# A change to a kernel

A Trainium2 kernel in raw Bass. Each change is traced through the code before it is run; then its result is given, and at the end why.

## The inputs

From the reference program:

~~~python
kernel_name = 'mk_gnn_preln_d2_gnn_r8_db41d7'
~~~

The reference program's inputs, by name, type and shape:

~~~text
x: float32 [6250, 256]
src: int32 [100000]
dst: int32 [100000]
edge_type_16: int32 [100000]
L0_gnn_Wf: float32 [16, 256, 256]
L0_gnn_Wb: float32 [16, 256, 256]
L0_gnn_loop_weight: float32 [256, 256]
L0_gnn_forward_bias: float32 [256]
L0_gnn_backward_bias: float32 [256]
L0_gnn_self_bias: float32 [256]
L1_gnn_W: float32 [256, 256]
L1_gnn_att_src: float32 [8, 32]
L1_gnn_att_dst: float32 [8, 32]
L1_gnn_bias: float32 [256]
~~~

## The kernel

This version passes the check below. Parts that the changes do not touch are left out, as marked.

~~~python
from contextlib import ExitStack
import concourse.bass as bass
from concourse import mybir
F32 = mybir.dt.float32
F16 = mybir.dt.float16
BF16 = mybir.dt.bfloat16
I16 = mybir.dt.int16
I32 = mybir.dt.int32
ALU = mybir.AluOpType
ACT = mybir.ActivationFunctionType
AX = mybir.AxisListType
P = 128
# ... lines 13 to 16 left out
class Link:
    def __init__(self, eng, sem):
        self.eng, self.sem, self.base, self.k = eng, sem, 0, 0
    def loop(self, i, per):
        self.start, self.per = self.base + self.k, per
        self.base = self.start + i * per
        self.k = 0
    def end_loop(self, n):
        assert self.k == self.per, (self.k, self.per)
        self.base, self.k = self.start + n * self.per, 0
    def __call__(self, ins, wait=True):
        ins.then_inc(self.sem, 1)
        self.k += 1
        if wait:
            self.eng.wait_ge(self.sem, self.base + self.k)
def build(nc, x, src, dst, typ, wf, wb, wloop, bf, bb, bself, w1, att_src, att_dst, b1, out):
    N, D = x.shape
    H, F_HEAD = att_src.shape
    R = wf.shape[0]
    E = src.shape[0]
    NB = -(-N // P)
    HALF = 8
# ... lines 39 to 44 stand in the diff
    TQ = T // 16
    IT2 = T // 16
    ARENA = 85120 // 4
    WREG = max(R * 2 * D, NB * D, 2 * T * H)
    SB = 7
    assert NB % SB == 0
    OB = 8
    OG = (NB - 1) // OB
    FULL = E // P
    REST = E - FULL * P
    with ExitStack() as ctx:
        def sb(name, shape, dt):
            return ctx.enter_context(nc.sbuf_tensor(name, shape, dt))
        def sem(name):
            return ctx.enter_context(nc.semaphore(name))
        bank = [ctx.enter_context(nc.psum_tensor(f"bank{i}", [P, 512], F32)) for i in range(8)]
        iota_row = sb("iota_row", [P, T], F16)
        iota_part = sb("iota_part", [P, 1], F32)
        ident16 = sb("ident16", [P, P], F16)
        ident32 = sb("ident32", [P, P], F32)
# ... lines 65 to 70 stand in the diff
            size = {F32: 4, I32: 4, F16: 2, BF16: 2}[dt]
            n = 1
            for d in shape:
                n *= d
            words = -(-n * size // 4)
            assert at % 4 == 0 and at // 4 + words <= ARENA, (at, words)
            v = arena[:, at // 4:at // 4 + words]
            if dt != F32:
                v = v.bitcast(dt)
            v = v[:, 0:n]
            if len(shape) == 2:
                v = v.rearrange("p (a b) -> p a b", b=shape[1])
            if len(shape) == 3:
                v = v.rearrange("p (a b c) -> p a b c", b=shape[1], c=shape[2])
            return v, at + 4 * words
        col, at = carve(0, [3, TG * P], I32)
        sort_at = at
# ... lines 88 to 95 stand in the diff
        oloc, at = carve(at, [STEP, P], F16)
        oblk, at = carve(at, [STEP, NB], F16)
        olocT16, at = carve(at, [STEP, P], F16)
        olocT32, at = carve(at, [STEP, P], F32)
        oblkT_all, at = carve(at, [STEP, P], F16)
        oblkT = oblkT_all[0:64]
# ... lines 102 to 113 stand in the diff
        ckb, at = carve(at, [T], F32)
        sort_end = at
        accf, at = carve(0, [NB * (D + H)], F32)
        rows, at = carve(at, [16, D + H], F32)
        acc0 = accf[:, 0:NB * D]
        oh, at = carve(at, [16, P], F32)
        ohT, at = carve(at, [16, P], F32)
        segmax, at1 = carve(0, [TQ * P], F32)
        locT, at1 = carve(at1, [TQ * P], F16)
# ... lines 123 to 127 left out
        wrel = wreg[:, 0:R * 2 * D].rearrange("p (r c o) -> p r c o", c=2, o=D)
# ... lines 129 to 134 left out
        sblk = [sb(f"sblk{s}", [P, T], I16) for s in range(2)]
        deg = [sb(f"deg{s}", [P, NB], F32) for s in range(2)]
        inv = [sb(f"inv{s}", [P, NB], F32) for s in range(2)]
# ... lines 138 to 144 left out
        minus1 = sb("minus1", [P, 1], F32)
        xin = sb("xin", [P, D], F32)
        xh = sb("xh", [P, D], F32)
        hT = sb("hT", [P, 2, P], F32)
        stage = sb("stage", [P, 2, 4 * D], F32)
# ... lines 150 to 173 left out
        hTd = scratch("hTd", (NB * P, 2 * P))
# ... lines 175 to 184 left out
        dv = sem("dv")
        a_oh = sem("a_oh")
        a_used = sem("a_used")
# ... lines 188 to 190 left out
        s_oh = sem("s_oh")
        s_tr = sem("s_tr")
        s_trcopied = sem("s_trcopied")
        s_c = sem("s_c")
        s_h = sem("s_h")
        s_g = sem("s_g")
        s_eq = sem("s_eq")
        s_rk = sem("s_rk")
        s_pos = sem("s_pos")
        p_oh = sem("p_oh")
# ... lines 201 to 206 left out
        w_in = sem("w_in")
        wb_in = sem("wb_in")
# ... lines 209 to 218 left out
        hT_in = sem("hT_in")
        loop_psum = sem("loop_psum")
        self_ready = sem("self_ready")
        self_out = sem("self_out")
# ... lines 223 to 229 stand in the diff
        oh_ready = sem("oh_ready")
        agg_done = sem("agg_done")
        acc_free = sem("acc_free")
# ... lines 233 to 270 left out
        pace = sem("pace")
# ... lines 272 to 274 left out
        w_all = sem("w_all")
# ... lines 276 to 280 left out
        gathered = [sem(f"gathered{u}") for u in range(16)]
        stage_sem = [[sem(f"table_out{s}_{j}") for j in range(2)] for s in range(2)]
# ... lines 283 to 289 left out
        def _(sp):
# ... lines 291 to 310 left out
            sp.dma_start(wrel, wf.rearrange("r (c i) o -> i r c o", i=P)).then_inc(w_in, 16)
            def table_rows(s, it):
                rows_of = table[s].rearrange("(n r) d -> n (r d)", r=R)
                for j in range(4):
                    sp.wait_ge(rel_copied, 8 * (s * NB + it) + 2 * (j + 1))
                    sp.dma_start(rows_of[bass.ds(it * P, P), j * 4 * D:(j + 1) * 4 * D], stage[:, j % 2, :]).then_inc(stage_sem[s][j % 2], 16)
            with sp.Fori(0, NB) as it:
                sp.wait_ge(xin_used, it + 1)
                sp.dma_start(xin[:, :], xpad[bass.ds(it * P, P), :]).then_inc(xin_in, 16)
                sp.wait_ge(hT_ready, it + 1)
                sp.dma_start(hTd[bass.ds(it * P, P), :], hT[:, :, :].rearrange("p c n -> p (c n)")).then_inc(hT_out, 16)
# ... lines 322 to 337 stand in the diff
                sp.wait_ge(n_grow, it + 1)
                sp.dma_start(gtab[bass.ds(it * P, P), :], grow[:, 0:D + H]).then_inc(n_out, 16)
                sp.dma_start(stab[bass.ds(it * P, P), :], grow[:, D:D + H]).then_inc(n_out, 16)
# ... lines 341 to 350 left out
        def _(pool):
            link = Link(pool, consts)
            pool.iota(iota_row[:, :], pattern=[[1, T]], base=0, channel_multiplier=0, allow_small_or_imprecise_dtypes=True).then_inc(consts, 1)
            pool.iota(iota_part[:, :], pattern=[[0, 1]], base=0, channel_multiplier=1, allow_small_or_imprecise_dtypes=True).then_inc(consts, 1)
            link.base = 2
            link(pool.memset(ident16[:, :], 0.0))
            link(pool.affine_select(out=ident16[:, :], in_=ident16[:, :], compare_op=ALU.not_equal, fill=1.0, base=0, pattern=[[-1, P]], channel_multiplier=1))
# ... lines 358 to 368 stand in the diff
                    for h in range(2):
                        half = 2 * (k * IT2 + it) + h
                        pool.wait_ge(free, half + 1)
                        pool.sem_inc(pace, 1)
                        pool.tensor_copy(idxst[:, h, :], idx[:, bass.ds(it * 16 + h * HALF, HALF)]).then_inc(idx_copied, 1)
                        pool.wait_ge(idx_copied, half + 1)
                        pool.sem_inc(pace, 1)
# ... lines 376 to 381 stand in the diff
                    pool.wait_ge(stage_sem[s][q], 16 * (2 * NB + 1))
                gather(s, table[s], lambda u: rows[:, u, 0:D], sidx[s], rows_free)
            pool.wait_ge(n_out, 32 * NB + 32)
            pool.wait_ge(idx_ready, 1)
# ... lines 386 to 392 stand in the diff
                act.wait_ge(col_psum, n + 1)
                nc.scalar.copy(col[:, n // TG, (n % TG) * P:(n % TG + 1) * P], bank[n % 2][:, 0:P]).then_inc(col_taken, 1)
            act.wait_ge(var_ready, 1)
            nc.scalar.activation(rstd[:, :], mv[:, :, 1], ACT.Sqrt, bias=eps[:, 0:1]).then_inc(std_ready, 1)
            act.wait_ge(consts, NCONST)
            act.sem_inc(hT_out, 16)
# ... lines 399 to 432 stand in the diff
            with act.Fori(0, NB) as it:
                act.wait_ge(n_T, it + 1)
                nc.scalar.activation(hT[:, :, :], bank[0][:, 0:2 * P].rearrange("p (c n) -> p c n", n=P), ACT.Relu).then_inc(n_hT, 1)
                act.wait_ge(n_out, 32 * (it + 1))
                act.sem_inc(pace, 1)
                act.wait_ge(n_psum, it + 1)
                nc.scalar.copy(grow[:, :], bank[1][:, 0:D + 2 * H]).then_inc(n_grow, 1)
            with act.Fori(0, IT2) as it:
                for h in range(2):
                    for u in range(h * HALF, (h + 1) * HALF):
                        act.wait_ge(gathered[u], 16 * (2 * IT2 + it + 1))
# ... lines 444 to 459 left out
            with act.Fori(0, IT2) as it:
# ... lines 461 to 466 left out
                for h in range(2):
                    for u in range(h * HALF, (h + 1) * HALF):
                        act.wait_ge(gathered[u], 16 * (3 * IT2 + it + 1))
                    act.sem_inc(pace, 1)
                    nc.scalar.copy(rows[:, h * HALF:(h + 1) * HALF, D:D + H], score[:, h * HALF:(h + 1) * HALF, :]).then_inc(weights_in, 1)
        @block.tensor
        def _(pe):
            pe.wait_ge(consts, NCONST)
            pe.wait_ge(nat_ready, 1)
            for n in range(NG):
                if n >= 2:
# ... lines 478 to 483 stand in the diff
                if s:
                    pe.wait_ge(p_taken, s)
                nc.tensor.matmul(bank[6][:, 0:NB], zero16[:, 0:P], zero16[:, 0:NB], start=True, stop=False)
# ... lines 487 to 493 stand in the diff
                nc.tensor.matmul(bank[6][:, 0:NB], zero16[:, 0:P], zero16[:, 0:NB], start=False, stop=True).then_inc(a_done, 1)
# ... lines 495 to 563 stand in the diff
                        mm.then_inc(p_used, 1)
                for c in range(2):
# ... lines 566 to 584 stand in the diff
                    mm = nc.tensor.transpose(bank[0][:, c * P:(c + 1) * P], xh[:, c * P:(c + 1) * P], ident32[:, :])
                mm.then_inc(n_T, 1)
                pe.wait_ge(n_hT, it + 1)
                pe.wait_ge(n_used, it + 1)
                for c in range(2):
                    mm = nc.tensor.matmul(bank[1][:, 0:D + 2 * H], hT[:, c, :], w1x[:, c, :], start=(c == 0), stop=(c == 1))
                mm.then_inc(n_psum, 1)
            pe.wait_ge(gm_T, 1)
            nc.tensor.transpose(bank[2][0:H, 0:P], gmd[:, :], ident32[:, :]).then_inc(gm_mm, 1)
# ... lines 594 to 596 left out
            with pe.Fori(0, TQ) as q:
                pe.wait_ge(f_stage, q + 1)
                for j in range(2):
                    mm = nc.tensor.transpose(bank[0][:, j * P:(j + 1) * P], stg[:, j, :], ident32[:, :])
# ... lines 601 to 604 left out
            with pe.Fori(0, IT2) as it:
                for h in range(2):
                    pe.wait_ge(oh_ready, 16 * (2 * IT2 + it) + HALF * (h + 1))
                    for u in range(HALF):
                        mm = nc.tensor.matmul(bank[2 + h][:, u * H:(u + 1) * H], oh[:, h * HALF + u, :],
# ... lines 610 to 612 left out
            with pe.Fori(0, IT2) as it:
                for q in range(4):
# ... lines 615 to 617 left out
                    for u in range(4):
                        mm = nc.tensor.transpose(bank[q % 2][:, u * P:(u + 1) * P], oh[:, 4 * q + u, :], ident32[:, :])
                    mm.then_inc(l_T, 1)
                pe.wait_ge(l_ohT, 4 * it + 4)
                for u in range(16):
                    if u % HALF == 0:
                        blks = load_blocks(mybir.EngineType.PE, 0, it * 16 + u)
                    blk = blks[u % HALF]
                    mm = nc.tensor.matmul(bank[2][:, u * 2 * H:(u + 1) * 2 * H], ohT[:, u, :],
                                          tab2[:, bass.ds(blk * 2 * H, 2 * H)], start=True, stop=True)
                mm.then_inc(l_look, 1)
                for h in range(2):
# ... lines 630 to 636 stand in the diff
        @block.vector
        def _(dve):
            V = nc.vector
            link = Link(dve, dv)
            V.memset(nat[:, 1:3, :, :], 0).then_inc(dv, 1)
            link.base = 1
# ... lines 643 to 665 left out
            dve.wait_ge(w_all, 16 * 8)
            for c in range(2):
                for j in range(2):
                    link(V.tensor_tensor(xh[:, :], w1x[:, c, 0:D], att_rows[:, j, :], ALU.mult))
                    link(V.tensor_reduce(w1x[:, c, D + j * H:D + (j + 1) * H], xh[:, :].rearrange("p (h f) -> p h f", h=H), AX.X, ALU.add))
            dve.sem_inc(xin_used, 1)
            dve.sem_inc(self_out, 16)
            dve.wait_ge(consts, NCONST)
# ... lines 674 to 708 stand in the diff
                dve.wait_ge(b_tot, 2 * (s + 1))
                link(V.tensor_scalar(toti[:, :], bank[7][:, 0:NB], 127.0, None, ALU.add))
                link(V.tensor_scalar(toti[:, :], toti[:, :], 7, None, ALU.arith_shift_right))
                link(V.tensor_copy(tot[:, :], toti[:, :]))
# ... lines 713 to 743 stand in the diff
                            dve.sem_inc(xin_used, 1)
                            dve.wait_ge(loop_psum, it + 1)
                            V.scalar_tensor_tensor(selfst[:, :], bank[7][:, 0:D], 2.0, selfst[:, :], ALU.mult, ALU.add).then_inc(self_ready, 1)
                link.end_loop(ITS)
# ... lines 748 to 768 stand in the diff
                    link(V.tensor_scalar(sloc[s][:, cs], bank[c][:, 0:TH], -1.0, None, ALU.add))
                    link(V.tensor_copy(ckb[:, cs], bank[2 + c][:, 0:TH]))
                    link(V.scalar_tensor_tensor(sidx[s][:, cs], bank[4 + c][:, 0:TH], 1024.0, ckb[:, cs], ALU.mult, ALU.add))
                dve.sem_inc(p_taken, 1)
            for s in range(2):
                link(V.tensor_scalar(has[s][:, :], deg[s][:, :], 0.0, None, ALU.is_gt), wait=False)
                link(V.tensor_scalar(inv[s][:, :], deg[s][:, :], 1.0, None, ALU.max))
# ... lines 776 to 782 stand in the diff
            def blocks_of(s, t):
                return load_blocks(mybir.EngineType.DVE, s, t)
            dve.wait_ge(acc_in, 16)
            for s in range(2):
                with dve.Fori(0, IT2) as it:
                    for h in range(2):
                        dve.wait_ge(rows_free, 2 * (s * IT2 + it) + h + 1)
                        dve.sem_inc(pace, 1)
                        blks = blocks_of(s, it * 16 + h * HALF)
                        one_hots_ready(s, it, h)
                        for u in range(h * HALF, (h + 1) * HALF):
                            blk = blks[u % HALF]
# ... lines 795 to 803 stand in the diff
                for s in range(2):
                    a = acc0[:, bass.ds(b * D, D)]
                    link(V.scalar_tensor_tensor(a, bias_rows[:, 1 + s, :], has[s][:, bass.ds(b, 1)], a, ALU.mult, ALU.add))
            link.end_loop(NB)
# ... lines 808 to 877 left out
            with dve.Fori(0, IT2) as it:
# ... lines 879 to 889 left out
                def message(u):
                    dve.wait_ge(gathered[u], 16 * (3 * IT2 + it + 1))
                    r = rows[:, u, 0:D].rearrange("p (h f) -> p h f", h=H)
                    V.tensor_tensor(r, r, score[:, u, :].unsqueeze(2).to_broadcast([P, H, F_HEAD]), ALU.mult).then_inc(msg_ready, 1)
                def add(u, blk):
# ... lines 895 to 901 stand in the diff
                    for u in range(h * HALF, (h + 1) * HALF):
                        message(u)
                        if u % HALF >= 2:
                            add(u - 2, blks[u % HALF - 2])
# ... lines 906 to 912 stand in the diff
            link(V.reciprocal(rden[:, :, :], rden[:, :, :]))
            dve.wait_ge(x1_in, 16)
            groups = [(g * OB, OB) for g in range(OG)] + [(NB - 1, 1)]
            for b0, n in groups:
                for b in range(b0, b0 + n):
                    r = af[:, b, 0:D].rearrange("p (h f) -> p h f", h=H)
                    link(V.tensor_tensor(r, r, rden[:, b, :].unsqueeze(2).to_broadcast([P, H, F_HEAD]), ALU.mult), wait=False)
                    link(V.tensor_tensor(x_all[:, b, :], x_all[:, b, :], bias_rows[:, 3, :], ALU.add))
# ... lines 921 to 938 left out
~~~

## The check

Each version is built for the chip and then run in the instruction-level simulator with its race detector on. The run must end, and the outputs must be finite and agree with the reference within bounds. A version can fail by a data race, a semaphore race, a deadlock, NaN or inf, wrong values, a read of memory that it has not written, or a refusal by the build. The simulator fills memory that was never written with NaN and refuses most reads of bytes that still belong to an earlier tile.

## Change 1, to the kernel above

~~~diff
--- before.py
+++ after.py
@@ -39,6 +39,8 @@
     STEP = 2 * HALF
     ET = -(-E // (P * STEP)) * STEP
     ITS = ET // STEP
+    EC = ET + STEP
+    STEPS = 2 * ITS + 2
     TG = -(-ET // P)
     T = -(-(E // P + NB) // 16) * 16
     TH = T // 2
@@ -65,6 +67,7 @@
         before16 = sb("before16", [P, P], F16)
         above32 = sb("above32", [P, P], F32)
         ones32 = sb("ones32", [P, P], F32)
+        ones16 = sb("ones16", [P, P], F16)
         zero16 = sb("zero16", [P, 512], F16)
         arena = sb("arena", [P, ARENA], F32)
         def carve(at, shape, dt):
@@ -88,8 +91,8 @@
         nat, at = carve(at, [3, TG, P], I32)
         natf, at = carve(at, [3, TG, P], F32)
         at = sort_at
-        keyloc, at = carve(at, [ET], F32)
-        keyblk, at = carve(at, [ET], F32)
+        keyloc, at = carve(at, [EC], F32)
+        keyblk, at = carve(at, [EC], F32)
         pay, at = carve(at, [3, ET], F32)
         tmpi, at = carve(at, [2, ET], I32)
         posf, at = carve(at, [ET], F32)
@@ -102,12 +105,13 @@
         hist, at = carve(at, [STEP, NB], F32)
         gsel, at = carve(at, [HALF, NB], F32)
         gs, at = carve(at, [HALF], F32)
-        rk, at = carve(at, [STEP], F32)
-        junk, at = carve(at, [P], F16)
+        equal, at = carve(at, [HALF, P], F16)
+        blkT, at = carve(at, [T], F16)
         cnt, at = carve(at, [NB], F32)
         tot, at = carve(at, [NB], F32)
         toti, at = carve(at, [NB], I32)
         tend, at = carve(at, [NB], F32)
+        tendT, at = carve(at, [1], F32)
         ohi, at = carve(at, [4, T], F16)
         olo, at = carve(at, [4, 3 * P], F16)
         olo = olo.rearrange("p a (k e) -> p a k e", e=P)
@@ -223,7 +227,13 @@
         self_stored = sem("self_stored")
         rel_psum = sem("rel_psum")
         rel_copied = sem("rel_copied")
-        node_mm_done = sem("node_mm_done")
+        tend_ready = sem("tend_ready")
+        tend_psum = sem("tend_psum")
+        tend_cmp = sem("tend_cmp")
+        blk_psum = sem("blk_psum")
+        blk_taken = sem("blk_taken")
+        s_wide = sem("s_wide")
+        s_rank = sem("s_rank")
         acc_in = sem("acc_in")
         idx_copied = sem("idx_copied")
         rows_free = sem("rows_free")
@@ -322,16 +332,16 @@
                 sp.wait_ge(self_ready, it + 1)
                 sp.dma_start(xself[bass.ds(it * P, P), :], selfst[:, :]).then_inc(self_out, 16)
                 table_rows(0, it)
-            sp.wait_ge(node_mm_done, NB)
+            sp.wait_ge(rel_psum, 8 * NB)
             sp.dma_start(wrel, wb.rearrange("r (c i) o -> i r c o", i=P)).then_inc(wb_in, 16)
             sp.wait_ge(hT_out, 16 * (NB + 1))
-            with sp.Fori(0, NB) as it:
-                sp.wait_ge(node_mm_done, NB + it)
-                sp.dma_start(hT[:, :, :].rearrange("p c n -> p (c n)"), hTd[bass.ds(it * P, P), :]).then_inc(hT_in, 16)
-                table_rows(1, it)
             sp.wait_ge(p_taken, 2)
             sp.wait_ge(self_out, 16 * (NB + 1))
             sp.dma_start(acc0.rearrange("p (b d) -> p b d", d=D), xself.rearrange("(b p) d -> p b d", p=P)).then_inc(acc_in, 16)
+            with sp.Fori(0, NB) as it:
+                sp.wait_ge(rel_psum, 8 * (NB + it))
+                sp.dma_start(hT[:, :, :].rearrange("p c n -> p (c n)"), hTd[bass.ds(it * P, P), :]).then_inc(hT_in, 16)
+                table_rows(1, it)
             sp.wait_ge(x1_ready, 1)
             sp.dma_start(x1d.rearrange("(b p) d -> p b d", p=P), acc0.rearrange("p (b d) -> p b d", d=D)).then_inc(x1_out, 16)
             with sp.Fori(0, NB) as it:
@@ -358,11 +368,12 @@
             link(pool.memset(ident32[:, :], 0.0))
             link(pool.affine_select(out=ident32[:, :], in_=ident32[:, :], compare_op=ALU.not_equal, fill=1.0, base=0, pattern=[[-1, P]], channel_multiplier=1))
             link(pool.memset(before16[:, :], 0.0))
-            link(pool.affine_select(out=before16[:, :], in_=before16[:, :], compare_op=ALU.is_gt, fill=-1.0, base=0, pattern=[[-1, P]], channel_multiplier=1))
+            link(pool.affine_select(out=before16[:, :], in_=before16[:, :], compare_op=ALU.is_gt, fill=-1.0, base=0, pattern=[[1, P]], channel_multiplier=-1))
             link(pool.memset(above32[:, :], 1.0))
             link(pool.affine_select(out=above32[:, :], in_=above32[:, :], compare_op=ALU.is_gt, fill=0.0, base=0, pattern=[[1, P]], channel_multiplier=-1))
             link(pool.memset(ones32[:, :], 1.0))
             link(pool.memset(zero16[:, :], 0.0))
+            link(pool.memset(ones16[:, :], 1.0))
             link(pool.memset(oblkT[:, :, :], 0.0))
             def gather(k, from_table, to, idx, free):
                 with pool.Fori(0, IT2) as it:
@@ -376,6 +387,16 @@
                         for u in range(HALF):
                             pool.indirect_dma_start(to(h * HALF + u), None, from_table,
                                                     bass.IndirectOffsetOnAxis(idxst[:, h, u:u + 1], 0)).then_inc(gathered[h * HALF + u], 16)
+            for s in range(2):
+                def widen(n, h):
+                    pool.wait_ge(s_trcopied, 2 * (s * (STEPS - 1) + n) + 1)
+                    pool.sem_inc(pace, 1)
+                    hs = slice(h * HALF, (h + 1) * HALF)
+                    pool.tensor_copy(olocT32[:, hs, :], olocT16[:, hs, :]).then_inc(s_wide, 1)
+                widen(0, 0)
+                with pool.Fori(0, ITS) as it:
+                    widen(2 * it + 1, 1)
+                    widen(2 * it + 2, 0)
             pool.wait_ge(p_taken, 2)
             for s in range(2):
                 for q in range(2):
@@ -386,7 +407,7 @@
             gather(2, stab, lambda u: ast[:, u, :], sidx[0], rows_free)
             pool.wait_ge(b_stage, TQ)
             gather(3, gtab, lambda u: rows[:, u, :], sidx[0], rows_free)
-        NCONST = 13
+        NCONST = 14
         @block.scalar
         def _(act):
             for n in range(NG):
@@ -399,34 +420,40 @@
             for s in range(2):
                 for q in range(2):
                     act.sem_inc(stage_sem[s][q], 16)
+            def relation_rows(s, it, groups, b0):
+                for g in groups:
+                    n = 8 * (s * NB + it) + g
+                    if g % 2 == 0:
+                        act.wait_ge(stage_sem[s][g // 2 % 2], 16 * (2 * it + g // 4 + 1))
+                        act.sem_inc(pace, 1)
+                    act.wait_ge(rel_psum, n + 1)
+                    nc.scalar.copy(stage[:, g // 2 % 2, (g % 2) * 2 * D:(g % 2 + 1) * 2 * D], bank[b0 + g % 2][:, :]).then_inc(rel_copied, 1)
             for s in range(2):
-                def relation_rows(it, groups):
-                    for g in groups:
-                        n = 8 * (s * NB + it) + g
-                        if g % 2 == 0:
-                            act.wait_ge(stage_sem[s][g // 2 % 2], 16 * (2 * it + g // 4 + 1))
-                            act.sem_inc(pace, 1)
-                        act.wait_ge(rel_psum, n + 1)
-                        nc.scalar.copy(stage[:, g // 2 % 2, (g % 2) * 2 * D:(g % 2 + 1) * 2 * D], bank[6 + g % 2][:, :]).then_inc(rel_copied, 1)
+                def turned(n, h):
+                    hs = slice(h * HALF, (h + 1) * HALF)
+                    act.wait_ge(s_tr, s * (STEPS - 1) + n + 1)
+                    nc.scalar.copy(olocT16[:, hs, :], bank[0][:, :].bitcast(F16).rearrange("p (t e) -> p t e", e=P)).then_inc(s_trcopied, 1)
+                    nc.scalar.copy(oblkT[0:NB, hs, :], bank[1][0:NB, :].bitcast(F16).rearrange("p (t e) -> p t e", e=P)).then_inc(s_trcopied, 1)
+                if s:
+                    act.wait_ge(s_wide, STEPS - 1)
+                turned(0, 0)
                 with act.Fori(0, ITS) as it:
                     for h in range(2):
-                        step = 2 * (s * ITS + it) + h
-                        hs = slice(h * HALF, (h + 1) * HALF)
-                        act.wait_ge(s_tr, step + 1)
-                        t16 = bank[0][:, :].bitcast(F16).rearrange("p (t e) -> p t e", e=P)
-                        nc.scalar.copy(olocT16[:, hs, :], t16).then_inc(s_trcopied, 1)
-                        nc.scalar.copy(olocT32[:, hs, :], t16).then_inc(s_trcopied, 1)
-                        nc.scalar.copy(oblkT[0:NB, hs, :], bank[1][0:NB, :].bitcast(F16).rearrange("p (t e) -> p t e", e=P)).then_inc(s_trcopied, 1)
+                        n = 2 * it + h + 1
+                        act.wait_ge(s_eq, s * 2 * ITS + n)
+                        act.wait_ge(s_rank, s * 2 * ITS + n)
+                        for c in range(2):
+                            nc.scalar.activation(equal[:, 4 * c:4 * c + 4, :], bank[4 + c][:, :].rearrange("p (t e) -> p t e", e=P), ACT.Relu,
+                                                 bias=minus1[:, 0:1]).then_inc(s_rk, 1)
+                        turned(n, (h + 1) % 2)
                         if h == 0 and s == 0:
                             act.wait_ge(hT_out, 16 * (it + 1))
                             act.wait_ge(xT_psum, it + 1)
                             nc.scalar.activation(hT[:, :, :], bank[6][:, 0:2 * P].rearrange("p (c n) -> p c n", n=P), ACT.Relu).then_inc(hT_ready, 1)
-                        act.wait_ge(s_eq, step + 1)
-                        for u in range(HALF):
-                            nc.scalar.activation(junk, bank[4 + u // 4][:, (u % 4) * P:(u % 4 + 1) * P], ACT.Relu, bias=minus1[:, 0:1],
-                                                 accum_out=rk[:, h * HALF + u:h * HALF + u + 1]).then_inc(s_rk, 1)
-                            act.wait_ge(s_rk, step * HALF + u + 1)
-                        relation_rows(it, range(4 * h, 4 * h + 4))
+                        if s == 0:
+                            relation_rows(0, it, range(4 * h, 4 * h + 4), 6)
+            with act.Fori(0, NB) as it:
+                relation_rows(1, it, range(8), 0)
             act.wait_ge(var_ready, 2)
             nc.scalar.activation(rstd[:, :], mv[:, :, 1], ACT.Sqrt, bias=eps[:, 0:1]).then_inc(std_ready, 1)
             act.sem_inc(n_out, 32)
@@ -478,6 +505,14 @@
                     pe.wait_ge(col_taken, n - 1)
                 nc.tensor.transpose(bank[n % 2][:, 0:P], natf[:, n // TG, n % TG, :], ident32[:, :]).then_inc(col_psum, 1)
             pe.wait_ge(col_taken, NG)
+            def relations(s, it, groups, b0):
+                for g in groups:
+                    n = 8 * (s * NB + it) + g
+                    if g > 1 or s == 1:
+                        pe.wait_ge(rel_copied, n - 1)
+                    for c in range(2):
+                        mm = nc.tensor.matmul(bank[b0 + g % 2][:, :], hT[:, c, :], wrel[:, 2 * g:2 * g + 2, c, :], start=(c == 0), stop=(c == 1))
+                    mm.then_inc(rel_psum, 1)
             pe.sem_inc(a_used, 2)
             pe.sem_inc(p_used, 4)
             for s in range(2):
@@ -487,7 +522,7 @@
                 with pe.Fori(0, ITS) as it:
                     for h in range(2):
                         step = 2 * (s * ITS + it) + h
-                        pe.wait_ge(a_oh, step + 1)
+                        pe.wait_ge(a_oh, (HALF + 1) * (step + 1))
                         for u in range(h * HALF, h * HALF + HALF):
                             mm = nc.tensor.matmul(bank[6][:, 0:NB], oloc[:, u, :], oblk[:, u, :], start=False, stop=False)
                         mm.then_inc(a_used, 1)
@@ -495,69 +530,75 @@
                 pe.wait_ge(b_cnt, s + 1)
                 nc.tensor.matmul(bank[7][:, 0:NB], ones32[:, :], cnt[:, :], start=True, stop=True).then_inc(b_tot, 1)
                 nc.tensor.matmul(bank[7][:, 64:64 + NB], above32[:, :], cnt[:, :], start=True, stop=True).then_inc(b_tot, 1)
-                pe.wait_ge(w_in if s == 0 else wb_in, 16)
-                pe.wait_ge(w_all, 16 * 8)
-                def relations(it, groups):
-                    for g in groups:
-                        n = 8 * (s * NB + it) + g
-                        if g > 1:
-                            pe.wait_ge(rel_copied, n - 1)
-                        for c in range(2):
-                            mm = nc.tensor.matmul(bank[6 + g % 2][:, :], hT[:, c, :], wrel[:, 2 * g:2 * g + 2, c, :], start=(c == 0), stop=(c == 1))
-                        mm.then_inc(rel_psum, 1)
+                pe.wait_ge(tend_ready, s + 1)
+                nc.tensor.transpose(bank[4][0:NB, 0:P], tend[:, :], ident32[:, :]).then_inc(tend_psum, 1)
+                pe.wait_ge(tend_cmp, s + 1)
+                for c in range(2):
+                    mm = nc.tensor.matmul(bank[4 + c][:, 0:TH], ones16[0:NB - 1, :], blkT[0:NB - 1, c * TH:(c + 1) * TH], start=True, stop=True)
+                mm.then_inc(blk_psum, 1)
+                pe.wait_ge(blk_taken, 2 * (s + 1))
+                def turn(n, h):
+                    pe.wait_ge(s_oh, (HALF + 1) * (s * STEPS + n + 1))
+                    t16 = bank[0][:, :].bitcast(F16).rearrange("p (t e) -> p t e", e=P)
+                    b16 = bank[1][:, :].bitcast(F16).rearrange("p (t e) -> p t e", e=P)
+                    for u in range(HALF):
+                        nc.tensor.transpose(t16[:, u, :], oloc[:, h * HALF + u, :], ident16[:, :])
+                        mm = nc.tensor.transpose(b16[0:NB, u, :], oblk[:, h * HALF + u, :], ident16[:, :])
+                    mm.then_inc(s_tr, 1)
+                    for u in range(HALF):
+                        mm = nc.tensor.matmul(bank[2][:, u * NB:(u + 1) * NB], oloc[:, h * HALF + u, :], oblk[:, h * HALF + u, :], start=True, stop=True)
+                    mm.then_inc(s_c, 1)
+                turn(0, 0)
+                if s == 0:
+                    pe.wait_ge(w_in, 16)
+                    pe.wait_ge(w_all, 16 * 8)
+                    pe.sem_inc(s_rank, 1)
                 with pe.Fori(0, ITS) as it:
                     for h in range(2):
-                        step = 2 * (s * ITS + it) + h
-                        us = range(h * HALF, h * HALF + HALF)
-                        pe.wait_ge(s_oh, step + 1)
-                        t16 = bank[0][:, :].bitcast(F16).rearrange("p (t e) -> p t e", e=P)
-                        b16 = bank[1][:, :].bitcast(F16).rearrange("p (t e) -> p t e", e=P)
-                        for u in us:
-                            nc.tensor.transpose(t16[:, u % HALF, :], oloc[:, u, :], ident16[:, :])
-                            mm = nc.tensor.transpose(b16[0:NB, u % HALF, :], oblk[:, u, :], ident16[:, :])
-                        mm.then_inc(s_tr, 1)
-                        for u in us:
-                            q = u % HALF
-                            mm = nc.tensor.matmul(bank[2][:, q * NB:(q + 1) * NB], oloc[:, u, :], oblk[:, u, :], start=True, stop=True)
-                        mm.then_inc(s_c, 1)
+                        n = 2 * it + h + 1
+                        pe.wait_ge(s_trcopied, 2 * (s * (STEPS - 1) + n))
+                        for u in range(HALF):
+                            o = bank[4 + u // 4][:, (u % 4) * P:(u % 4 + 1) * P]
+                            q = h * HALF + u
+                            nc.tensor.matmul(o, olocT16[:, q, :], olocT16[:, q, :], start=True, stop=False)
+                            nc.tensor.matmul(o, oblkT[:, q, :], oblkT[:, q, :], start=False, stop=False)
+                            mm = nc.tensor.matmul(o, ident16[:, :], before16[:, :], start=False, stop=True)
+                        mm.then_inc(s_eq, 1)
+                        pe.wait_ge(s_h, HALF * (s * (STEPS - 1) + n))
+                        turn(n, (h + 1) % 2)
                         if h == 0 and s == 0:
                             pe.wait_ge(xh_ready, it + 1)
                             for c in range(2):
                                 mm = nc.tensor.transpose(bank[6][:, c * P:(c + 1) * P], xh[:, c * P:(c + 1) * P], ident32[:, :])
                             mm.then_inc(xT_psum, 1)
-                        pe.wait_ge(s_trcopied, 3 * (step + 1))
-                        for u in us:
-                            q = u % HALF
-                            o = bank[4 + q // 4][:, (q % 4) * P:(q % 4 + 1) * P]
-                            nc.tensor.matmul(o, olocT16[:, u, :], olocT16[:, u, :], start=True, stop=False)
-                            nc.tensor.matmul(o, oblkT[:, u, :], oblkT[:, u, :], start=False, stop=False)
-                            mm = nc.tensor.matmul(o, ident16[:, :], before16[:, :], start=False, stop=True)
-                        mm.then_inc(s_eq, 1)
-                        pe.wait_ge(s_h, (step + 1) * HALF)
-                        for u in us:
-                            q = u % HALF
-                            mm = nc.tensor.matmul(bank[3][:, q * NB:(q + 1) * NB], olocT32[:, u, :], hist[:, u, :], start=True, stop=True)
+                        pe.wait_ge(s_wide, s * (STEPS - 1) + n)
+                        for u in range(HALF):
+                            q = h * HALF + u
+                            nc.tensor.matmul(bank[3][:, u * NB:(u + 1) * NB], olocT32[:, q, :], hist[:, q, :], start=True, stop=True)
+                        pe.wait_ge(s_rk, 2 * (s * 2 * ITS + n))
+                        for u in range(HALF):
+                            c = HALF * NB + u
+                            mm = nc.tensor.matmul(bank[3][:, c:c + 1], equal[:, u, :], ones16[:, 0:1], start=True, stop=True)
                         mm.then_inc(s_g, 1)
+                        pe.sem_inc(s_rank, 1)
                         if h == 0 and s == 0:
                             pe.wait_ge(hT_ready, it + 1)
                             for c in range(2):
                                 mm = nc.tensor.matmul(bank[7][:, 0:D], hT[:, c, :], wl[:, c, :], start=(c == 0), stop=(c == 1))
                             mm.then_inc(loop_psum, 1)
                             pe.wait_ge(self_ready, it + 1)
-                        if h == 0 and s == 1:
-                            pe.wait_ge(hT_in, 16 * (it + 1))
-                        relations(it, range(4 * h, 4 * h + 4))
-                        if h == 1:
-                            pe.wait_ge(rel_copied, 8 * (s * NB + it) + 8)
-                            pe.sem_inc(node_mm_done, 1)
-                        pe.wait_ge(s_rk, (step + 1) * HALF)
+                        if s == 0:
+                            relations(0, it, range(4 * h, 4 * h + 4), 6)
+                            if h == 1:
+                                pe.wait_ge(rel_copied, 8 * (it + 1))
                 pe.wait_ge(s_pos, s + 1)
+                pe.wait_ge(s_trcopied, 2 * (s + 1) * (STEPS - 1))
                 for c in range(2):
                     for k in range(3):
                         nc.tensor.matmul(bank[2 * k + c][:, 0:TH], zero16[:, 0:P], zero16[:, 0:TH], start=True, stop=False)
                 with pe.Fori(0, ET // 4) as it:
                     for u in range(4):
-                        pe.wait_ge(p_oh, 4 * (s * (ET // 4) + it) + u + 1)
+                        pe.wait_ge(p_oh, 4 * (4 * (s * (ET // 4) + it) + u + 1))
                         for k in range(3):
                             for c in range(2):
                                 mm = nc.tensor.matmul(bank[2 * k + c][:, 0:TH], olo[:, u, k, :], ohi[:, u, c * TH:(c + 1) * TH], start=False, stop=False)
@@ -566,19 +607,26 @@
                     for k in range(3):
                         mm = nc.tensor.matmul(bank[2 * k + c][:, 0:TH], zero16[:, 0:P], zero16[:, 0:TH], start=False, stop=True)
                 mm.then_inc(p_done, 1)
-            def sum_tiles(k):
-                with pe.Fori(0, IT2) as it:
-                    for h in range(2):
-                        half = 2 * (k * IT2 + it) + h
-                        for u in range(h * HALF, (h + 1) * HALF):
-                            pe.wait_ge(oh_ready, HALF * half + u % HALF + 1)
-                            pe.wait_ge(gathered[u], 16 * (k * IT2 + it + 1))
-                            pe.wait_ge(acc_free, 16 * (k * IT2 + it) + u + 1)
-                            nc.tensor.matmul(bank[u % 8][:, 0:D], oh[:, u, :], rows[:, u, 0:D], start=True, stop=True).then_inc(agg_done, 1)
-                        pe.wait_ge(agg_done, 16 * (k * IT2 + it) + (h + 1) * HALF)
-                        pe.sem_inc(rows_free, 1)
-            for k in range(2):
-                sum_tiles(k)
+            def sum_tiles(k, it, nodes):
+                for h in range(2):
+                    half = 2 * (k * IT2 + it) + h
+                    for u in range(h * HALF, (h + 1) * HALF):
+                        pe.wait_ge(oh_ready, HALF * half + u % HALF + 1)
+                        pe.wait_ge(gathered[u], 16 * (k * IT2 + it + 1))
+                        pe.wait_ge(acc_free, 16 * (k * IT2 + it) + u + 1)
+                        nc.tensor.matmul(bank[4 + u % 4][:, 0:D], oh[:, u, :], rows[:, u, 0:D], start=True, stop=True).then_inc(agg_done, 1)
+                        if nodes and u % 2:
+                            relations(1, it, [u // 2], 0)
+                    pe.wait_ge(agg_done, 16 * (k * IT2 + it) + (h + 1) * HALF)
+                    pe.sem_inc(rows_free, 1)
+            pe.wait_ge(wb_in, 16)
+            with pe.Fori(0, NB) as it:
+                pe.wait_ge(hT_in, 16 * (it + 1))
+                sum_tiles(0, it, True)
+            with pe.Fori(NB, IT2) as it:
+                sum_tiles(0, it, False)
+            with pe.Fori(0, IT2) as it:
+                sum_tiles(1, it, False)
             with pe.Fori(0, NB) as it:
                 pe.wait_ge(n_xh, it + 1)
                 for c in range(2):
@@ -630,7 +678,7 @@
                     for u in range(h * HALF, (h + 1) * HALF):
                         pe.wait_ge(msg_ready, 16 * it + u + 1)
                         pe.wait_ge(weights_in, 2 * it + h + 1)
-                        pe.wait_ge(acc_free, 16 * (2 * IT2 + it) + u + 1 - 4)
+                        pe.wait_ge(acc_free, 16 * (2 * IT2 + it) + u + 1)
                         nc.tensor.matmul(bank[4 + u % 4][:, 0:D + H], oh[:, u, :], rows[:, u, :], start=True, stop=True).then_inc(agg_done, 1)
                     pe.wait_ge(agg_done, 16 * (2 * IT2 + it) + (h + 1) * HALF)
                     pe.sem_inc(rows_free, 1)
@@ -674,35 +722,34 @@
             dve.wait_ge(col_taken, NG)
             for s in range(2):
                 key, other = (col[:, s, 0:ET], col[:, 1 - s, 0:ET])
+                link(V.memset(keyblk[:, ET:EC], -1.0), wait=False)
+                link(V.memset(keyloc[:, ET:EC], 0.0), wait=False)
                 ty = col[:, 2, 0:ET]
                 link(V.tensor_scalar(tmpi[:, 0, :], key, 7, None, ALU.arith_shift_right), wait=False)
                 link(V.tensor_scalar(tmpi[:, 1, :], key, 127, None, ALU.bitwise_and))
-                link(V.tensor_copy(keyblk[:, :], tmpi[:, 0, :]), wait=False)
-                link(V.tensor_copy(keyloc[:, :], tmpi[:, 1, :]))
+                link(V.tensor_copy(keyblk[:, 0:ET], tmpi[:, 0, :]), wait=False)
+                link(V.tensor_copy(keyloc[:, 0:ET], tmpi[:, 1, :]))
                 link(V.tensor_scalar(posf[:, :], key, 0.0, None, ALU.is_ge))
-                link(V.scalar_tensor_tensor(pay[:, 0, :], keyloc[:, :], 1.0, posf[:, :], ALU.add, ALU.mult))
+                link(V.scalar_tensor_tensor(pay[:, 0, :], keyloc[:, 0:ET], 1.0, posf[:, :], ALU.add, ALU.mult))
                 link(V.scalar_tensor_tensor(pay[:, 1, :], other, 16.0, ty, ALU.mult, ALU.add))
                 link(V.tensor_tensor(tmpi[:, 0, :], pay[:, 1, :], posf[:, :], ALU.mult))
                 link(V.tensor_scalar(tmpi[:, 1, :], tmpi[:, 0, :], 1023, None, ALU.bitwise_and))
                 link(V.tensor_copy(pay[:, 1, :], tmpi[:, 1, :]))
                 link(V.tensor_scalar(tmpi[:, 1, :], tmpi[:, 0, :], 10, None, ALU.arith_shift_right))
                 link(V.tensor_copy(pay[:, 2, :], tmpi[:, 1, :]))
-                def one_hots(it, h, per_link):
-                    q = h * HALF
-                    for u in range(q, q + HALF):
-                        V.tensor_scalar(oloc[:, u, :], iota_row[:, 0:P], keyloc[:, bass.ds(it * STEP + u, 1)], None, ALU.is_equal).then_inc(dv, 1)
-                        link.k += 1
-                    kb = keyblk[:, bass.ds(it * STEP + q, HALF)].unsqueeze(2).to_broadcast([P, HALF, NB])
+                def local_one_hots(t, h, done):
+                    for u in range(HALF):
+                        V.tensor_scalar(oloc[:, h * HALF + u, :], iota_row[:, 0:P], keyloc[:, bass.ds(t + u, 1)], None, ALU.is_equal).then_inc(done, 1)
+                def block_one_hots(t, h, done):
+                    kb = keyblk[:, bass.ds(t, HALF)].unsqueeze(2).to_broadcast([P, HALF, NB])
                     ib = iota_row[:, 0:NB].unsqueeze(1).to_broadcast([P, HALF, NB])
-                    return V.tensor_tensor(oblk[:, q:q + HALF, :], ib, kb, ALU.is_equal)
+                    V.tensor_tensor(oblk[:, h * HALF:(h + 1) * HALF, :], ib, kb, ALU.is_equal).then_inc(done, 1)
                 with dve.Fori(0, ITS) as it:
-                    link.loop(it, 2 * HALF + 2)
                     for h in range(2):
-                        step = 2 * (s * ITS + it) + h
-                        dve.wait_ge(a_used, step + 1)
-                        link(one_hots(it, h, None))
-                        dve.sem_inc(a_oh, 1)
-                link.end_loop(ITS)
+                        dve.wait_ge(a_used, 2 * (s * ITS + it) + h + 1)
+                        dve.sem_inc(pace, 1)
+                        local_one_hots(it * STEP + h * HALF, h, a_oh)
+                        block_one_hots(it * STEP + h * HALF, h, a_oh)
                 dve.wait_ge(a_done, s + 1)
                 link(V.tensor_copy(cnt[:, :], bank[6][:, 0:NB]))
                 V.tensor_copy(deg[s][:, :], cnt[:, :]).then_inc(b_cnt, 1)
@@ -713,31 +760,39 @@
                 link(V.tensor_tensor_scan(tend[:, :], tot[:, :], tot[:, :], 0.0, ALU.add, ALU.bypass))
                 link(V.tensor_tensor(tot[:, :], tend[:, :], tot[:, :], ALU.subtract))
                 link(V.scalar_tensor_tensor(hist[:, 0, :], tot[:, :], 128.0, bank[7][:, 64:64 + NB], ALU.mult, ALU.add))
-                link(V.memset(ckb[:, :], 0.0))
-                for b in range(NB - 1):
-                    link(V.scalar_tensor_tensor(ckb[:, :], iota_row[:, :], tend[:, b:b + 1], ckb[:, :], ALU.is_ge, ALU.add))
-                link(V.tensor_copy(sblk[s][:, :], ckb[:, :]))
-                PER = 2 * (HALF + 1 + 3) + (1 if s == 0 else 0)
+                dve.sem_inc(tend_ready, 1)
+                dve.wait_ge(tend_psum, s + 1)
+                link(V.tensor_copy(tendT[0:NB, :], bank[4][0:NB, 0:1]))
+                V.tensor_scalar(blkT[0:NB, :], iota_row[0:NB, :], tendT[0:NB, 0:1], None, ALU.is_ge).then_inc(tend_cmp, 1)
+                dve.wait_ge(blk_psum, s + 1)
+                for c in range(2):
+                    V.tensor_copy(sblk[s][:, c * TH:(c + 1) * TH], bank[4 + c][:, 0:TH]).then_inc(blk_taken, 1)
+                def count_on(n, h, first=False):
+                    for u in range(HALF):
+                        q = h * HALF + u
+                        if u or not first:
+                            dve.wait_ge(s_h, HALF * (s * (STEPS - 1) + n) + u)
+                        V.tensor_tensor(hist[:, (q + 1) % STEP, :], hist[:, q, :], bank[2][:, u * NB:(u + 1) * NB], ALU.add).then_inc(s_h, 1)
+                for n in range(2):
+                    local_one_hots(n * HALF, n, s_oh)
+                    block_one_hots(n * HALF, n, s_oh)
+                dve.wait_ge(s_c, s * (STEPS - 1) + 1)
+                count_on(0, 0, first=s == 0)
                 with dve.Fori(0, ITS) as it:
-                    link.loop(it, PER)
+                    link.loop(it, 2 * 3 + (1 if s == 0 else 0))
                     if s == 0:
                         dve.wait_ge(xin_in, 16 * (it + 1))
                         V.tensor_scalar(xh[:, :], xin[:, :], mv2[:, bass.ds(2 * it, 1)], rstd[:, bass.ds(it, 1)], ALU.subtract, ALU.mult).then_inc(xh_ready, 1)
                     for h in range(2):
-                        step = 2 * (s * ITS + it) + h
-                        q = h * HALF
-                        link(one_hots(it, h, None))
-                        dve.sem_inc(s_oh, 1)
-                        dve.wait_ge(s_c, step + 1)
-                        for u in range(HALF):
-                            n = q + u
-                            V.tensor_tensor(hist[:, (n + 1) % STEP, :], hist[:, n, :], bank[2][:, u * NB:(u + 1) * NB], ALU.add).then_inc(s_h, 1)
-                            dve.wait_ge(s_h, step * HALF + u + 1)
-                        dve.wait_ge(s_g, step + 1)
-                        link(V.tensor_tensor(gsel[:, :, :], bank[3][:, 0:HALF * NB].rearrange("p (t b) -> p t b", b=NB), oblk[:, q:q + HALF, :], ALU.mult))
+                        n = 2 * it + h + 1
+                        local_one_hots(it * STEP + (h + 2) * HALF, h, s_oh)
+                        dve.wait_ge(s_g, s * 2 * ITS + n)
+                        link(V.tensor_tensor(gsel[:, :, :], bank[3][:, 0:HALF * NB].rearrange("p (t b) -> p t b", b=NB), oblk[:, h * HALF:(h + 1) * HALF, :], ALU.mult))
+                        block_one_hots(it * STEP + (h + 2) * HALF, h, s_oh)
                         link(V.tensor_reduce(gs[:, :], gsel[:, :, :], AX.X, ALU.add))
-                        dve.wait_ge(s_rk, (step + 1) * HALF)
-                        link(V.tensor_tensor(posf[:, bass.ds(it * STEP + q, HALF)], gs[:, :], rk[:, q:q + HALF], ALU.add))
+                        link(V.tensor_tensor(posf[:, bass.ds(it * STEP + h * HALF, HALF)], gs[:, :], bank[3][:, HALF * NB:HALF * (NB + 1)], ALU.add))
+                        dve.wait_ge(s_c, s * (STEPS - 1) + n + 1)
+                        count_on(n, (h + 1) % 2)
                         if h == 0 and s == 0:
                             dve.wait_ge(self_out, 16 * (it + 1))
                             link(V.tensor_tensor(selfst[:, :], xin[:, :], bias_rows[:, 0, :], ALU.add))
@@ -748,21 +803,18 @@
                 link(V.tensor_copy(tmpi[:, 0, :], posf[:, :]))
                 link(V.tensor_scalar(tmpi[:, 1, :], tmpi[:, 0, :], 7, None, ALU.arith_shift_right), wait=False)
                 link(V.tensor_copy(posf[:, :], tmpi[:, 0, :]))
-                link(V.tensor_copy(keyblk[:, :], tmpi[:, 1, :]), wait=False)
+                link(V.tensor_copy(keyblk[:, 0:ET], tmpi[:, 1, :]), wait=False)
                 link(V.tensor_scalar(tmpi[:, 0, :], tmpi[:, 0, :], 127, None, ALU.bitwise_and))
-                link(V.tensor_copy(keyloc[:, :], tmpi[:, 0, :]))
+                link(V.tensor_copy(keyloc[:, 0:ET], tmpi[:, 0, :]))
                 dve.sem_inc(s_pos, 1)
                 with dve.Fori(0, ET // 4) as it:
                     for u in range(4):
                         dve.wait_ge(p_used, 4 * (s * (ET // 4) + it) + u + 1)
                         t = bass.ds(it * 4 + u, 1)
-                        V.tensor_scalar(ohi[:, u, :], iota_row[:, :], keyblk[:, t], None, ALU.is_equal).then_inc(dv, 1)
+                        dve.sem_inc(pace, 1)
+                        V.tensor_scalar(ohi[:, u, :], iota_row[:, :], keyblk[:, t], None, ALU.is_equal).then_inc(p_oh, 1)
                         for k in range(3):
-                            V.tensor_scalar(olo[:, u, k, :], iota_row[:, 0:P], keyloc[:, t], pay[:, k, t], ALU.is_equal, ALU.mult).then_inc(dv, 1)
-                        n = 16 * it + 4 * u + 4
-                        dve.wait_ge(dv, link.base + link.k + n)
-                        dve.sem_inc(p_oh, 1)
-                link.base += 4 * ET
+                            V.tensor_scalar(olo[:, u, k, :], iota_row[:, 0:P], keyloc[:, t], pay[:, k, t], ALU.is_equal, ALU.mult).then_inc(p_oh, 1)
                 dve.wait_ge(p_done, s + 1)
                 for c in range(2):
                     cs = slice(c * TH, (c + 1) * TH)
@@ -776,7 +828,7 @@
                 link(V.reciprocal(inv[s][:, :], inv[s][:, :]))
                 link(V.tensor_tensor(inv[s][:, :], inv[s][:, :], has[s][:, :], ALU.mult))
             dve.sem_inc(rows_free, 2)
-            dve.sem_inc(acc_free, 8)
+            dve.sem_inc(acc_free, 4)
             def one_hots_ready(s, it, h):
                 for u in range(h * HALF, (h + 1) * HALF):
                     V.tensor_scalar(oh[:, u, :], iota_row[:, 0:P], sloc[s][:, bass.ds(it * 16 + u, 1)], None, ALU.is_equal).then_inc(oh_ready, 1)
@@ -795,9 +847,9 @@
                             a = acc0[:, bass.ds(blk * D, D)]
                             tg = 16 * (s * IT2 + it) + u
                             dve.wait_ge(agg_done, tg + 1)
-                            dve.wait_ge(acc_free, 8 + tg)
-                            V.scalar_tensor_tensor(a, bank[u % 8][:, 0:D], inv[s][:, bass.ds(blk, 1)], a, ALU.mult, ALU.add).then_inc(acc_free, 1)
-            dve.wait_ge(acc_free, 8 + 2 * T)
+                            dve.wait_ge(acc_free, 4 + tg)
+                            V.scalar_tensor_tensor(a, bank[4 + u % 4][:, 0:D], inv[s][:, bass.ds(blk, 1)], a, ALU.mult, ALU.add).then_inc(acc_free, 1)
+            dve.wait_ge(acc_free, 4 + 2 * T)
             acc3 = acc0.rearrange("p (b d) -> p b d", d=D)
             with dve.Fori(0, NB) as b:
                 link.loop(b, 2)
@@ -895,7 +947,7 @@
                     a = accf[:, bass.ds(blk * (D + H), D + H)]
                     tg = 16 * (2 * IT2 + it) + u
                     dve.wait_ge(agg_done, tg + 1)
-                    dve.wait_ge(acc_free, 8 + tg)
+                    dve.wait_ge(acc_free, 4 + tg)
                     V.tensor_tensor(a, a, bank[4 + u % 4][:, 0:D + H], ALU.add).then_inc(acc_free, 1)
                 for h in range(2):
                     blks = blocks_of(0, it * 16 + h * HALF)
@@ -906,7 +958,7 @@
                     add(u - 1, blks[HALF - 2])
                     add(u, blks[HALF - 1])
             link.end_loop(IT2)
-            dve.wait_ge(acc_free, 8 + 3 * T)
+            dve.wait_ge(acc_free, 4 + 3 * T)
             dve.sem_inc(fin_start, 1)
             af = accf.rearrange("p (b d) -> p b d", d=D + H)
             link(V.tensor_scalar(rden[:, :, :], af[:, :, D:D + H], TINY, None, ALU.max))
~~~

### Trace

1. The diff in order.
 - Sizes: `EC = ET + STEP`, `STEPS = 2 * ITS + 2`. New SBUF: `ones16`, `equal`, `blkT`, `tendT`; `keyloc`/`keyblk` grow; `rk`, `junk` go.
 - Semaphores: `node_mm_done` leaves; `tend_*`, `blk_*`, `s_wide`, `s_rank` enter.
 - SP: the `acc0` load moves ahead of the second node loop, which is paced by `rel_psum`.
 - Pool: `before16` is mirrored, `ones16` is set, `widen` fills `olocT32`; `NCONST` is 14.
 - ACT: `turned`, `equal`, and relation rows for s=1 in their own loop on banks 0/1.
 - PE: sort loop pipelined by one step, ranks by matmul into bank 3, sums on banks 4-7 with `relations(1, ...)` between.
 - DVE: one-hots counted on `a_oh`, `s_oh`, `p_oh`; block table through PE; `acc_free` starts at 4.

2. Sizes. `bank[...][:, :]` filled by two relations gives D=256. `NB % 7 == 0`, `(NB - 1)` grouped by 8 plus one tail, and `HALF * NB` columns within a bank give NB=49. The node loops pair with the ITS loop, so ITS=49, ET=784, EC=800, STEPS=100, TG=7. Bank 3 uses 392+8=400 of 512 columns. T fits two banks, so TH≤512.

3. Arena in 4-byte words: `col` 0-2688; `keyloc`, `keyblk` 800 each; `pay` 2352; `tmpi` 1568; `posf` 784, ending at 8992. `oloc` to 10016, `oblk` to 10408, `olocT16` to 11432, `olocT32` to 13480, `oblkT` to 14504. The rest, at T=832, ends near 20077 of 21280, more than 4 KB spare. `acc0` spans words 0-12544.

4. Count phase. Each half raises `a_oh` by 8+1; PE waits `(HALF + 1) * (step + 1)`: 9, 18, ..., 1764. Buffers return through `a_used`, seeded with 2. Counts agree.

5. Block table. DVE links `tend`, raises `tend_ready`; PE transposes into bank 4; DVE reads it, writes `blkT`, raises `tend_cmp`; PE writes banks 4/5 with K=48; DVE copies, and PE waits `blk_taken` before equality. Summing 48 comparisons equals the old loop over `NB - 1`. Sound, no bank conflict.

6. One-hots. The prologue makes steps 0, 1; loop step n makes n+1, up to it=48, h=1: columns 792-800, exactly EC. The tail is set to block -1, so step 98 adds zero to `hist`. PE waits `9 * (s * 100 + n + 1)`, n=0..98. Does `local_one_hots` overwrite half h while `turn(n - 1)` reads it? `count_on(n - 1)` waited for that turn's `s_c`. `block_one_hots` comes after the linked `gsel`. Closed.

7. `hist` and bank 2. `count_on(n)` runs after `s_g` n, so G of step n-1 has read its half. Bank 2 is rewritten by `turn(n)` only after `s_h` 8*(99s+n). Bank 3 is rewritten in loop n+1 after `s_h` including `count_on(n)`, which DVE issues after reading bank 3. Links per trip: 3+3, plus 1 for s=0, matching `2 * 3 + 1`.

8. Banks 0/1, 4/5, `equal`. `turn(n)` follows `s_trcopied` 2*(99s+n), so `turned(n - 1)` is done. Equality in loop n+1 follows `s_rk` 2*(98s+n). Is `equal` overwritten while rank matmuls read it, `s_rank` being a bare sequencer increment? ACT also waits `s_eq` n, raised by a matmul after those; the Trainium skill states that matmuls complete in program order. Closed.

9. Rank value. The new `before16` is 0 for f>p, else -1. Relu(2+0-1)=1 marks p before f; the matmul with `ones16` sums over p. This counts earlier equal keys, as before.

10. Stage and nodes. Does ACT rewrite `stage` for s=1 while s=0 stores run, since `stage_sem[1]` starts at 16? The first `relations(1, ...)` follows `gathered`, and Pool gathers only after `stage_sem[0]` is full. Closed. `hT` is reloaded after `rel_psum` 8*(49+it); PE waits `hT_in`. Odd u gives groups 0..7. `gather(1)` needs `stage_sem[1]` full, and the loop 0..48 supplies it without needing `gather(1)`: no cycle.

11. `acc_free` with 4 banks: tile tg waits for tg+1, so tile tg-4 has been read. The third pass drops its `- 4`, consistent with the new seed.

12. `widen`. Pool makes 99 copies per s, n=0..98. PE waits `pe.wait_ge(s_wide, s * (STEPS - 1) + n)` with n at most 98: for s=1 this is 197, meaning copies 0..97. For s=0, copy 98 is covered by `act.wait_ge(s_wide, STEPS - 1)` ahead of s=1. Who waits for copy 98 of s=1, value 198? The name is new, so every wait is printed, and none asks for 198.

13. Does that copy touch reused memory? `widen(98, 0)` reads `olocT16` half 0, words 10408-10920, and writes `olocT32` half 0, words 11432-12456. Both lie inside `acc0`. SP loads `acc0` after `sp.wait_ge(p_taken, 2)` and `self_out`. `p_taken` comes from DVE after `p_done`; PE's path there waits `s_pos` and `s_trcopied` 396, which covers ACT's two copies but only enables Pool's copy. `self_out` comes from SP's own stores plus a DVE increment. Pool's own `p_taken` wait orders Pool after DVE, not the reverse. DVE's adds into `acc0` follow `acc_in`, and ordering through later Pool gathers comes after the DMA has been issued.

14. So the last Pool write and the `acc0` DMA write overlap in words 11432-12456 with no semaphore chain between them. In time the scatter phase lies between them, so values would probably survive. A detector that follows ordering would still report it.

15. Every other handoff closes, and no deadlock, uninitialised read or bad operand was found. The unwaited `widen(98, 0)` of s=1 is the one fault, present on every schedule as an unordered pair. The forecast is a data race; the remaining chance of passing rests on the detector seeing the accesses as far apart.

Verdict before the run: it fails with a data race (chance of passing: 27 in 100).

### Result

The version failed with a data race.

~~~text
RaceCondition: Single-core race (core 0)
WRITE(arena) without proper synchronization with prior op READ(arena) which is Pool instruction #217, but this WRITE is only synchronized with Pool instructions through #216. The current op is SDMA packets on HWDGE queue of SP (qSPDynamicHW) engines 0,1,2,3,4,5,6,7,8,9,10,11,12,13,14,15 (#365 on engine 0).
Prior Instruction I-323 :  PL TensorCopy out=[dt.float32@arena_set+11432:[[21280, 128], [1, 1024]]] in=[dt.float16@arena_set+20816:[[42560, 128], [1, 1024]]]  update:S[s_wide]++1
Current Instruction I-138 :  SP DMACopy wait:S[self_out]>=800 out=[dt.float32@arena_set:[[21280, 128], [256, 49], [1, 256]]] in=[dt.float32@xself_set:[[256, 128], [32768, 49], [1, 256]]] queue=qSPDynamicHW mode=Copy oob_is_err=True cce_op=AluOpType.bypass single_packet=False ant_dge_precooked=True  update:S[acc_in]+=16
~~~

## Trying a fix

Steps 12 to 14 found it: I-323 is `widen(98, 0)` of the second sort, word 11432 being `olocT32` half 0, and I-138 is the `acc0` load. SP is ordered through Pool #216, not #217, because nobody waits for `s_wide` 198. Only SP needs that wait, before its load.

~~~diff
--- before.py
+++ after.py
@@ -337,4 +337,5 @@
             sp.wait_ge(hT_out, 16 * (NB + 1))
             sp.wait_ge(p_taken, 2)
+            sp.wait_ge(s_wide, 2 * (STEPS - 1))
             sp.wait_ge(self_out, 16 * (NB + 1))
             sp.dma_start(acc0.rearrange("p (b d) -> p b d", d=D), xself.rearrange("(b p) d -> p b d", p=P)).then_inc(acc_in, 16)
~~~

Each sort makes 1 + 2 * 49 = 99 copies, so `2 * (STEPS - 1)` is 198, exactly the total, and the wait covers both the read of `olocT16` and the write of `olocT32`. Pool's last copy needs only ACT's `s_trcopied` 395, which asks nothing of SP's later stores, so no deadlock arises. No space changes. The remaining risk is a second fault in the later passes, such as `stage` or the four sum banks, that this race hid. Chance of passing: 85 in 100.

The patched version passed the check.

The run confirms that ordering SP's `acc0` load after Pool's last copy removes the race and that no other fault was hidden behind it in the simulator; the patched version was not run on a chip. The patch cures the fault and keeps the whole change. It gives up only the freedom of that load to run beside the last copy. By the code, a PE wait for the same count after the sort loop of the second sort (`s == 1`) would also serve, since `p_done` and `p_taken` carry it on to SP; this was not run. The same literal count after the loop of the first sort could never be met, because only 99 copies exist by then.

## Why change 1 failed

The deciding rule comes from the message and the code: every earlier access to the same bytes must be ordered before the overwrite. The page "Trainium Architecture — The Big Picture" of the Trainium skill calls unsynchronised concurrent access a real hazard. Before the change ACT filled `olocT32` and PE waited for `s_trcopied` at every step, so `p_taken` covered it. A late Pool copy would overwrite loaded values; whether Pool can lag that far on a chip is not run.

The trace in hindsight. Steps 12 and 13 decided it and hold. The message names the read of `olocT16`, while step 14 stressed the write to `olocT32`; the load covers both ranges, and one wait orders both. Step 14's "values would probably survive" is a guess about timing that no run shows. Step 15's doubt whether the detector would report a pair so far apart is settled: it did, as step 14 said. The patched version passed, which agrees with step 15 that the other handoffs close.

To carry over. When a software-pipelined loop gains an extra tail trip, count the tail's completion increments against the largest wait of any consumer. Do it for every engine that touches memory which a later phase reuses, even if the tail's result is never read. Where no wait reaches the tail, look for another chain that orders it before the reuse, and add a wait if there is none.
